# Float32r operand splits, with layer-norm work shared between the vector and GpSimd engines and statistics run one unit earlier

A Trainium2 kernel in raw Bass, reviewed for correctness before it was run.

## The reference

~~~python
import numpy as np
import jax
import jax.numpy as jnp
def _softmax(x, axis=-1):
    return jax.nn.softmax(x, axis=axis)
def _gelu(x):
    return jax.nn.gelu(x, approximate=True)
def _silu(x):
    return jax.nn.silu(x)
def _sigmoid(x):
    return jax.nn.sigmoid(x)
def _layernorm(x, axis=-1, eps=1e-5):
    m = jnp.mean(x, axis=axis, keepdims=True)
    v = jnp.var(x, axis=axis, keepdims=True)
    return (x - m) / jnp.sqrt(v + eps)
def _scatter_add(tgt, idx, src, axis=0):
    return tgt.at[idx].add(src)
def _segment_sum(src, seg, n):
    return jax.ops.segment_sum(src, seg, n)
kernel_name = 'mk_adj_preln_d1_adj_128_31e29c'
def setup_inputs(seed: int = 0):
    np.random.seed(seed)
    _w = jnp.asarray
    def _rec_inputs():
        import jax
        import jax.numpy as jnp
        _gk = jax.random.key(seed)
        x = -0.0002928 + 1 * jax.random.normal(jax.random.fold_in(_gk, 1), (8, 2048, 128), jnp.float32)
        _a = jax.random.bernoulli(jax.random.fold_in(_gk, 2), 0.00195312, (2048, 2048))
        _a = jnp.logical_or(_a, jnp.swapaxes(_a, -1, -2))
        _a = jnp.logical_or(_a, jnp.eye(2048, dtype=bool))
        _af = _a.astype(jnp.float32)
        _af = _af * jax.random.uniform(jax.random.fold_in(_gk, 3), (2048, 2048), jnp.float32, 0.05, 0.0846872)
        adj = _af
        return x, adj
    x, adj = _rec_inputs()
    def _L0_gnn_setup():
        import jax, jax.numpy as jnp
        import numpy as np
        from jax import lax
        CONV_ORDER = 3
        def _chebyshev(adj, x, order):
            def step(carry, _):
                nxt = jnp.einsum('ij,bjc->bic', adj, carry)
                return (nxt, nxt)
            _, xs = lax.scan(step, x, None, length=order)
            return jnp.moveaxis(xs, 0, -1)
        key = jax.random.key(seed)
        k1, k2, k3, k4 = jax.random.split(key, 4)
        B, E, C_in, C_out, K, n_adjs = (8, 4096, 128, 128, CONV_ORDER, 2)
        x_1 = jax.random.normal(k1, (B, E, C_in), dtype=jnp.float32)
        adj0 = jax.random.normal(k2, (E, E), dtype=jnp.float32) / np.sqrt(E)
        adj1 = jax.random.normal(k3, (E, E), dtype=jnp.float32) / np.sqrt(E)
        kdim = K * n_adjs + 1
        std = 1.414 * np.sqrt(2.0 / float((C_in + C_out) * kdim))
        weight_1 = std * jax.random.normal(k4, (C_in, C_out, kdim), dtype=jnp.float32)
        return {'x_1': x_1, 'adj0': adj0, 'adj1': adj1, 'weight_1': weight_1}
    _L0_gnn_all = _L0_gnn_setup()
    _L0_gnn_in = {k: v for k, v in _L0_gnn_all.items() if k in ('weight_1', )}
    del _L0_gnn_all
    return {
        "x": x,
        "adj": adj,
        "L0_gnn_weight_1": _L0_gnn_in["weight_1"],
    }
def reference(x, adj, L0_gnn_weight_1):
    import jax
    import jax.numpy as jnp
    def _L0_gnn_ref(x_1, adj0, adj1, weight_1):
        import jax, jax.numpy as jnp
        import numpy as np
        from jax import lax
        CONV_ORDER = 3
        def _chebyshev(adj, x, order):
            def step(carry, _):
                nxt = jnp.einsum('ij,bjc->bic', adj, carry)
                return (nxt, nxt)
            _, xs = lax.scan(step, x, None, length=order)
            return jnp.moveaxis(xs, 0, -1)
        parts = [x_1[..., None], _chebyshev(adj0, x_1, CONV_ORDER), _chebyshev(adj1, x_1, CONV_ORDER)]
        x_all = jnp.concatenate(parts, axis=3)
        y_1 = jnp.einsum('bnik,iok->bno', x_all, weight_1)
        return y_1
    h = jnp.maximum(_layernorm(x, axis=-1), 0.0)
    x = x + _L0_gnn_ref(h, adj, adj, L0_gnn_weight_1)
    return x
_drawn_inputs = setup_inputs
def setup_inputs(seed=0):
    import zlib
    import numpy as np
    out = dict(_drawn_inputs(seed))
    spreads = {}
    factors = {}
    for name, (base, spread) in spreads.items():
        noise = np.random.default_rng([zlib.crc32(name.encode()), seed]).standard_normal(out[name].shape)
        drawn = base * np.exp(spread * noise) if base else spread * noise
        out[name] = jnp.asarray(drawn.astype(out[name].dtype))
    for name, factor in factors.items():
        out[name] = (out[name] * factor).astype(out[name].dtype)
    return out
~~~

## The kernel before

This version passed the check below.

~~~python
from contextlib import ExitStack
import concourse.bass as bass
import concourse.mybir as mybir
P = 128
B, N, C = 8, 2048, 128
NB = N // P
HB = B // 2
W = HB * C
PW = W // 2
TERMS = 4
HOPS = 3
STAGES = 2 * HOPS
PAIRS = NB // 2
CH = NB * P // 2
EPS = 1e-5
F32 = mybir.dt.float32
F32R = mybir.dt.float32
ALU = mybir.AluOpType
ACT = mybir.ActivationFunctionType
def build(nc, x, adj, weight, out):
    ctx = ExitStack()
    with ctx:
        def sb(name, shape, dt=F32):
            return ctx.enter_context(nc.sbuf_tensor(name, shape, dt))
        def pb(name, shape):
            return ctx.enter_context(nc.psum_tensor(name, shape, F32))
        def sem(name):
            return ctx.enter_context(nc.semaphore(name))
        def sems(name):
            return [sem(f"{name}{slot}") for slot in range(2)]
        spill = nc.dram_tensor("y_spill", [2 * NB, P, 3 * W], F32, kind="Internal").ap()
        u_hi = sb("u_hi", [P, 2, NB, W], F32R)
        u_lo = sb("u_lo", [P, 2, NB, W], F32R)
        a_raw = sb("a_raw", [P, 2, CH])
        a_hi = sb("a_hi", [P, 2, NB * P], F32R)
        a_lo = sb("a_lo", [P, 2, NB * P], F32R)
        y_in = sb("y_in", [P, 2, W])
        x_res = sb("x_res", [P, 2, W])
        u_sum = sb("u_sum", [P, W])
        x_in = sb("x_in", [P, 2, W])
        x_norm = sb("x_norm", [P, 2, W])
        ht_hi = sb("ht_hi", [P, 2, PW], F32R)
        ht_lo = sb("ht_lo", [P, 2, PW], F32R)
        y_out = sb("y_out", [P, 2, 3 * W])
        v_hi = sb("v_hi", [P, TERMS * C], F32R)
        v_lo = sb("v_lo", [P, TERMS * C], F32R)
        ident = sb("ident", [P, P])
        bn = sb("bn", [P, HB, 6])
        mean_var = sb("mean_var", [P, HB, 2])
        std = sb("std", [P, HB])
        rstd = sb("rstd", [P, HB])
        eps = sb("eps", [P, 1])
        w_raw = y_out[:, 0, :]
        ps_hop = [pb(f"ps_hop{s}", [P, W]) for s in range(2)]
        ps_turn = [pb(f"ps_turn{s}", [P, 512]) for s in range(2)]
        ps_proj = [pb(f"ps_proj{s}", [P, 2, TERMS * C]) for s in range(2)]
        w_landed = sem("w_landed")
        w_summed = sem("w_summed")
        v_hi_ready = sem("v_hi_ready")
        v_ready = sem("v_ready")
        ident_zero = sem("ident_zero")
        ident_ready = sem("ident_ready")
        eps_ready = sem("eps_ready")
        x_landed = sems("x_landed")
        bn_ready = sem("bn_ready")
        stats_ready = sem("stats_ready")
        std_ready = sem("std_ready")
        rstd_ready = sem("rstd_ready")
        norm_ready = sems("norm_ready")
        turned = sems("turned")
        ht_hi_ready = sems("ht_hi_ready")
        ht_ready = sems("ht_ready")
        projected = sems("projected")
        proj_hi_ready = sems("proj_hi_ready")
        proj_ready = sems("proj_ready")
        spilled = sems("spilled")
        a_landed = sems("a_landed")
        a_hi_ready = sems("a_hi_ready")
        a_ready = sems("a_ready")
        hop_done = sems("hop_done")
        y_landed = sems("y_landed")
        res_landed = sems("res_landed")
        summed = sems("summed")
        u_hi_ready = sem("u_hi_ready")
        u_ready = sem("u_ready")
        out_ready = sems("out_ready")
        stored = sem("stored")
        def final(s):
            return s % HOPS == HOPS - 1
        def inner_before(s):
            return NB * (s - s // HOPS)
        def ds(start, size):
            return bass.ds(start, size)
        def rows(tensor, copy, ib):
            return tensor[:, copy, ds(ib, 1), :].rearrange("p a w -> p (a w)")
        def pair_rows(tensor, copy, ib, w):
            return tensor[:, copy, ds(ib, 1), w * PW:(w + 1) * PW].rearrange("p a (b c) -> p (a b) c", b=2)
        def pair_terms(v, w):
            return y_out[:, v, :].rearrange("p (k q b c) -> p k q b c", k=3, q=2, b=2)[:, :, w]
        block = ctx.enter_context(nc.Block())
        @block.sync
        def _(sp):
            def load_x(unit, v, turn):
                if turn is not None:
                    sp.wait_ge(norm_ready[v], turn)
                sp.dma_start(x_in[:, v, :], x[ds(unit, 1), :, :].rearrange("a p w -> (a p) w")
                             ).then_inc(x_landed[v], 16)
            def load_a(ib, u, turn):
                for c in range(2):
                    if turn is not None:
                        sp.wait_ge(a_ready[u], 2 * turn + c + 1)
                    sp.dma_start(a_raw[:, c, :],
                                 adj[ds(ib, 1), :, c * CH:(c + 1) * CH].rearrange("a p w -> (a p) w")
                                 ).then_inc(a_landed[c], 16)
            def load_y(s, ib, u):
                k = HOPS - 1 - s % HOPS
                unit = NB * (s // HOPS) + ib
                sp.dma_start(y_in[:, u, :],
                             spill[ds(unit, 1), :, k * W:(k + 1) * W].rearrange("a p w -> (a p) w")
                             ).then_inc(y_landed[u], 16)
                if final(s):
                    sp.dma_start(x_res[:, u, :], x[ds(unit, 1), :, :].rearrange("a p w -> (a p) w")
                                 ).then_inc(res_landed[u], 16)
            sp.dma_start(w_raw[:, 0:7 * C], weight).then_inc(w_landed, 16)
            load_x(0, 0, None)
            load_x(1, 1, None)
            load_a(0, 0, None)
            with sp.Fori(0, PAIRS) as i:
                for v in range(2):
                    load_x(2 * i + 2 + v, v, i + 1)
            for s in range(STAGES):
                n0 = PAIRS * s
                proj = s == HOPS - 1
                if s % HOPS == 0:
                    for v in range(2):
                        sp.wait_ge(spilled[v], 16 * PAIRS * (s // HOPS + 1))
                if s == 0:
                    load_y(s, 0, 0)
                if final(s):
                    sp.wait_ge(summed[1], n0)
                def turn(i, last):
                    n = n0 + i
                    for u in range(2):
                        if u == 0:
                            nxt = (s, 2 * i + 1)
                        elif not last:
                            nxt = (s, 2 * i + 2)
                        elif s < STAGES - 1:
                            nxt = (s + 1, 0)
                        else:
                            break
                        load_a(nxt[1], u, n)
                        if nxt[0] % HOPS == 0 and nxt[0] != s:
                            for v in range(2):
                                sp.wait_ge(spilled[v], 16 * PAIRS * (nxt[0] // HOPS + 1))
                        if final(s) and s == nxt[0]:
                            sp.wait_ge(out_ready[1 - u], PAIRS * (s // HOPS) + i + u)
                        elif not (u == 0 and isinstance(n, int) and n == 0):
                            sp.wait_ge(summed[1 - u], n + u)
                        load_y(*nxt, 1 - u)
                        if proj and not last:
                            load_x(NB + 2 * i + 2 + u, u, PAIRS + i + 1)
                with sp.Fori(0, PAIRS - 1) as i:
                    turn(i, False)
                turn(PAIRS - 1, True)
        @block.gpsimd
        def _(pool):
            nc.gpsimd.memset(ident[:], 0.0).then_inc(ident_zero, 1)
            nc.gpsimd.memset(eps[:], EPS).then_inc(eps_ready, 1)
            pool.wait_ge(ident_zero, 1)
            nc.gpsimd.affine_select(out=ident[:], in_=ident[:], compare_op=ALU.not_equal, fill=1.0,
                                    base=0, pattern=[[-1, P]], channel_multiplier=1
                                    ).then_inc(ident_ready, 1)
            def store_y(unit, v):
                for w in range(2):
                    pool.wait_ge(proj_hi_ready[w], unit + 1)
                pool.dma_start(spill[ds(unit, 1), :, :].rearrange("a p w -> (a p) w"),
                               y_out[:, v, :]).then_inc(spilled[v], 16)
            def store_out(unit, u, m):
                pool.wait_ge(out_ready[u], m + 1)
                pool.dma_start(out[ds(unit, 1), :, :].rearrange("a p w -> (a p) w"),
                               u_sum[:]).then_inc(stored, 16)
            with pool.Fori(0, PAIRS) as i:
                for v in range(2):
                    store_y(2 * i + v, v)
            with pool.Fori(0, PAIRS) as i:
                for v in range(2):
                    store_out(2 * i + v, v, i)
                    store_y(NB + 2 * i + v, v)
            with pool.Fori(0, PAIRS) as i:
                for v in range(2):
                    store_out(NB + 2 * i + v, v, PAIRS + i)
            pool.wait_ge(stored, 16 * 2 * NB)
        @block.tensor
        def _(pe):
            def turn_pair(w, unit, v, turn):
                pe.wait_ge(norm_ready[v], turn + 1)
                pe.wait_ge(ht_ready[w], unit)
                for b in range(2):
                    last = nc.tensor.transpose(ps_turn[w][:, b * P:(b + 1) * P],
                                               x_norm[:, v, w * PW + b * C:w * PW + (b + 1) * C], ident[:])
                last.then_inc(turned[w], 1)
            def project(w, unit):
                pe.wait_ge(ht_ready[w], unit + 1)
                pe.wait_ge(proj_ready[w], unit)
                for b in range(2):
                    cols = slice(b * P, (b + 1) * P)
                    for n, (h, v) in enumerate(((ht_hi, v_lo), (ht_hi, v_hi), (ht_lo, v_hi))):
                        last = nc.tensor.matmul(ps_proj[w][:, b, :], h[:, w, cols], v[:],
                                                start=n == 0, stop=n == 2)
                last.then_inc(projected[w], 1)
            def hop(s, u, n):
                r = s % 2
                pe.wait_ge(summed[u], n)
                for jb in range(NB):
                    if jb in (0, NB // 2):
                        pe.wait_ge(a_ready[u], 2 * n + 1 + jb // (NB // 2))
                    if jb in (0, NB - 2, NB - 1):
                        rows = NB - 2 if jb == 0 else jb + 1
                        if s % HOPS:
                            pe.wait_ge(u_ready, inner_before(s) - NB + rows)
                        else:
                            for w in range(2):
                                pe.wait_ge(proj_ready[w], NB * (s // HOPS) + rows)
                    cols = slice(jb * P, (jb + 1) * P)
                    nc.tensor.matmul(ps_hop[u][:], a_hi[:, u, cols], u_lo[:, r, jb, :],
                                     start=jb == 0, stop=False)
                    nc.tensor.matmul(ps_hop[u][:], a_hi[:, u, cols], u_hi[:, r, jb, :],
                                     start=False, stop=False)
                    last = nc.tensor.matmul(ps_hop[u][:], a_lo[:, u, cols], u_hi[:, r, jb, :],
                                            start=False, stop=jb == NB - 1)
                last.then_inc(hop_done[u], 1)
            pe.wait_ge(ident_ready, 1)
            turn_pair(0, 0, 0, 0)
            pe.wait_ge(v_ready, 1)
            with pe.Fori(0, PAIRS) as i:
                for v in range(2):
                    unit = 2 * i + v
                    turn_pair(1, unit, v, i)
                    project(0, unit)
                    turn_pair(0, unit + 1, 1 - v, i + v)
                    project(1, unit)
            for s in range(STAGES):
                if s != HOPS - 1:
                    with pe.Fori(0, PAIRS) as i:
                        for u in range(2):
                            hop(s, u, PAIRS * s + i)
                    continue
                turn_pair(1, NB, 0, PAIRS)
                def turn(i, last):
                    for u in range(2):
                        unit = NB + 2 * i + u
                        hop(s, u, PAIRS * s + i)
                        for w in range(2):
                            project(w, unit)
                        if not (last and u == 1):
                            for w in range(2):
                                turn_pair(w, unit + 1, 1 - u, PAIRS + i + u)
                with pe.Fori(0, PAIRS - 1) as i:
                    turn(i, False)
                turn(PAIRS - 1, True)
        @block.scalar
        def _(act):
            def relu_turned(w, unit):
                act.wait_ge(turned[w], unit + 1)
                act.wait_ge(projected[w], unit)
                nc.scalar.activation(ht_hi[:, w, :], ps_turn[w][:, 0:PW], ACT.Relu
                                     ).then_inc(ht_hi_ready[w], 1)
            def std_dev(unit):
                act.wait_ge(stats_ready, unit + 1)
                nc.scalar.activation(std[:], mean_var[:, :, 1], ACT.Sqrt, bias=eps[:]
                                     ).then_inc(std_ready, 1)
            def proj_hi(write, ib, w, unit, v, turn):
                act.wait_ge(projected[w], unit + 1)
                nc.scalar.activation(pair_rows(u_hi, write, ib, w), ps_proj[w][:, :, 3 * C:4 * C], ACT.Copy)
                act.wait_ge(spilled[v], 16 * turn)
                nc.scalar.activation(pair_terms(v, w), ps_proj[w][:, :, 0:3 * C].rearrange(
                    "p b (k c) -> p k b c", k=3), ACT.Copy).then_inc(proj_hi_ready[w], 1)
            def split_hi(u, n):
                act.wait_ge(hop_done[u], n)
                for c in range(2):
                    blocks = 2 * n + u + 1
                    act.wait_ge(a_landed[c], 16 * blocks)
                    nc.scalar.activation(a_hi[:, u, c * CH:(c + 1) * CH], a_raw[:, c, :], ACT.Copy
                                         ).then_inc(a_hi_ready[u], 1)
            def hop_hi(s, u, n, ib):
                act.wait_ge(summed[u], n + 1)
                nc.scalar.activation(rows(u_hi, (s + 1) % 2, ib), u_sum[:], ACT.Copy
                                     ).then_inc(u_hi_ready, 1)
            act.wait_ge(eps_ready, 1)
            std_dev(0)
            act.wait_ge(w_summed, 1)
            nc.scalar.activation(v_hi[:], w_raw[:, 0:TERMS * C], ACT.Copy).then_inc(v_hi_ready, 1)
            relu_turned(0, 0)
            std_dev(1)
            def project_turn(i):
                for v in range(2):
                    unit = 2 * i + v
                    relu_turned(1, unit)
                    proj_hi(0, unit, 0, unit, v, i)
                    relu_turned(0, unit + 1)
                    std_dev(unit + 2)
                    proj_hi(0, unit, 1, unit, v, i)
            with act.Fori(0, PAIRS // 2) as i:
                project_turn(i)
            split_hi(0, 0)
            with act.Fori(PAIRS // 2, PAIRS) as i:
                project_turn(i)
            for s in range(STAGES):
                proj = s == HOPS - 1
                if proj:
                    relu_turned(1, NB)
                def turn(i, last):
                    n = PAIRS * s + i
                    for u in range(2):
                        ib = 2 * i + u
                        unit = NB + ib
                        end = last and u == 1
                        if not (s == STAGES - 1 and end):
                            split_hi(1 - u, n + u)
                        if proj and not last:
                            std_dev(unit + 2)
                        if not final(s):
                            hop_hi(s, u, n, ib)
                        if proj:
                            for w in range(2):
                                proj_hi((s + 1) % 2, ib, w, unit, u, PAIRS + i)
                            if not end:
                                for w in range(2):
                                    relu_turned(w, unit + 1)
                if final(s):
                    with act.Fori(0, PAIRS - 1) as i:
                        turn(i, False)
                    turn(PAIRS - 1, True)
                else:
                    with act.Fori(0, PAIRS) as i:
                        turn(i, False)
        @block.vector
        def _(dve):
            def batch_stats(unit, v, turn):
                dve.wait_ge(x_landed[v], 16 * (turn + 1))
                dve.wait_ge(stats_ready, unit)
                for b in range(HB):
                    last = nc.vector.bn_stats(bn[:, b, :], x_in[:, v, b * C:(b + 1) * C])
                last.then_inc(bn_ready, 1)
            def mean_and_var():
                for b in range(HB):
                    last = nc.vector.bn_aggr(mean_var[:, b, :], bn[:, b, :])
                last.then_inc(stats_ready, 1)
            def normalise(unit, v, turn):
                dve.wait_ge(std_ready, unit + 1)
                dve.wait_ge(norm_ready[1 - v], turn + v)
                nc.vector.reciprocal(rstd[:], std[:]).then_inc(rstd_ready, 1)
                if not (isinstance(turn, int) and turn == 0):
                    dve.wait_ge(turned[1], unit - 1)
                dve.wait_ge(rstd_ready, unit + 1)
                for b in range(HB):
                    cols = slice(b * C, (b + 1) * C)
                    last = nc.vector.tensor_scalar(x_norm[:, v, cols], x_in[:, v, cols],
                                                   mean_var[:, b, 0:1], rstd[:, b:b + 1],
                                                   ALU.subtract, ALU.mult)
                last.then_inc(norm_ready[v], 1)
            def turned_lo(w, unit):
                dve.wait_ge(ht_hi_ready[w], unit + 1)
                nc.vector.scalar_tensor_tensor(out=ht_lo[:, w, :], in0=ps_turn[w][:, 0:PW], scalar=0.0,
                                               in1=ht_hi[:, w, :].bitcast(F32), op0=ALU.max,
                                               op1=ALU.subtract).then_inc(ht_ready[w], 1)
            def proj_lo(write, ib, w, unit):
                dve.wait_ge(proj_hi_ready[w], unit + 1)
                nc.vector.tensor_tensor(pair_rows(u_lo, write, ib, w), ps_proj[w][:, :, 3 * C:4 * C],
                                        pair_rows(u_hi, write, ib, w).bitcast(F32), ALU.subtract
                                        ).then_inc(proj_ready[w], 1)
            def split_lo(u, n):
                for c in range(2):
                    cols = slice(c * CH, (c + 1) * CH)
                    dve.wait_ge(a_hi_ready[u], 2 * n + c + 1)
                    nc.vector.tensor_tensor(a_lo[:, u, cols], a_raw[:, c, :],
                                            a_hi[:, u, cols].bitcast(F32), ALU.subtract
                                            ).then_inc(a_ready[u], 1)
            def hop_sum(s, u, n, ib):
                dve.wait_ge(hop_done[u], n + 1)
                dve.wait_ge(y_landed[u], 16 * (n + 1))
                if final(s):
                    dve.wait_ge(stored, 16 * (NB * (s // HOPS) + ib))
                else:
                    dve.wait_ge(u_ready, inner_before(s) + ib)
                nc.vector.tensor_tensor(u_sum[:], ps_hop[u][:], y_in[:, u, :], ALU.add
                                        ).then_inc(summed[u], 1)
                if final(s):
                    m = n - PAIRS * s + PAIRS * (s // HOPS)
                    dve.wait_ge(res_landed[u], 16 * (m + 1))
                    dve.wait_ge(summed[u], n + 1)
                    nc.vector.tensor_tensor(u_sum[:], u_sum[:], x_res[:, u, :], ALU.add
                                            ).then_inc(out_ready[u], 1)
                else:
                    dve.wait_ge(u_hi_ready, inner_before(s) + ib + 1)
                    nc.vector.tensor_tensor(rows(u_lo, (s + 1) % 2, ib), u_sum[:],
                                            rows(u_hi, (s + 1) % 2, ib).bitcast(F32), ALU.subtract
                                            ).then_inc(u_ready, 1)
            batch_stats(0, 0, 0)
            dve.wait_ge(bn_ready, 1)
            mean_and_var()
            dve.wait_ge(w_landed, 16)
            nc.vector.tensor_tensor(w_raw[:, C:4 * C], w_raw[:, C:4 * C], w_raw[:, 4 * C:7 * C], ALU.add
                                    ).then_inc(w_summed, 1)
            normalise(0, 0, 0)
            batch_stats(1, 1, 0)
            dve.wait_ge(bn_ready, 2)
            dve.wait_ge(norm_ready[0], 1)
            mean_and_var()
            dve.wait_ge(v_hi_ready, 1)
            nc.vector.tensor_tensor(v_lo[:], w_raw[:, 0:4 * C], v_hi[:].bitcast(F32), ALU.subtract
                                    ).then_inc(v_ready, 1)
            turned_lo(0, 0)
            normalise(1, 1, 0)
            def project_turn(i):
                for v in range(2):
                    unit = 2 * i + v
                    batch_stats(unit + 2, v, i + 1)
                    dve.wait_ge(bn_ready, unit + 3)
                    dve.wait_ge(norm_ready[1 - v], i + 1 + v)
                    turned_lo(1, unit)
                    proj_lo(0, unit, 0, unit)
                    mean_and_var()
                    turned_lo(0, unit + 1)
                    normalise(unit + 2, v, i + 1)
                    proj_lo(0, unit, 1, unit)
            with dve.Fori(0, PAIRS // 2) as i:
                project_turn(i)
            split_lo(0, 0)
            with dve.Fori(PAIRS // 2, PAIRS) as i:
                project_turn(i)
            for s in range(STAGES):
                proj = s == HOPS - 1
                if final(s):
                    dve.wait_ge(u_ready, inner_before(s))
                if s == HOPS:
                    dve.wait_ge(stored, 16 * NB)
                if proj:
                    turned_lo(1, NB)
                def turn(i, last):
                    n = PAIRS * s + i
                    for u in range(2):
                        ib = 2 * i + u
                        unit = NB + ib
                        end = last and u == 1
                        if proj and not last:
                            batch_stats(unit + 2, u, PAIRS + i + 1)
                            dve.wait_ge(bn_ready, unit + 3)
                            dve.wait_ge(norm_ready[1 - u], PAIRS + i + 1 + u)
                        if not (s == STAGES - 1 and end):
                            split_lo(1 - u, n + u)
                        if proj and not last:
                            mean_and_var()
                            normalise(unit + 2, u, PAIRS + i + 1)
                        hop_sum(s, u, n, ib)
                        if proj:
                            for w in range(2):
                                proj_lo((s + 1) % 2, ib, w, unit)
                            if not end:
                                for w in range(2):
                                    turned_lo(w, unit + 1)
                if final(s):
                    with dve.Fori(0, PAIRS - 1) as i:
                        turn(i, False)
                    turn(PAIRS - 1, True)
                else:
                    with dve.Fori(0, PAIRS) as i:
                        turn(i, False)
def kernel(x, adj, L0_gnn_weight_1):
    import numpy as np
    import concourse.bacc as bacc
    from concourse.bass_utils import run_bass_kernel_spmd
    x_units = np.ascontiguousarray(
        x.reshape(2, HB, NB, P, C).transpose(0, 2, 3, 1, 4)).reshape(2 * NB, P, W)
    panels = np.ascontiguousarray(
        adj.reshape(NB, P, NB, P).transpose(0, 3, 2, 1)).reshape(NB, P, NB * P)
    weight = np.ascontiguousarray(L0_gnn_weight_1.transpose(0, 2, 1)).reshape(C, 7 * C)
    nc = bacc.Bacc("TRN2", target_bir_lowering=False, num_devices=1)
    arrays = {"x_units": x_units, "panels": panels, "weight": weight}
    args = [nc.dram_tensor(name, a.shape, F32, kind="ExternalInput").ap() for name, a in arrays.items()]
    out = nc.dram_tensor("out", (2 * NB, P, W), F32, kind="ExternalOutput").ap()
    build(nc, *args, out)
    got = run_bass_kernel_spmd(nc, [arrays], core_ids=[0]).results[0]["out"]
    return got.reshape(2, NB, P, HB, C).transpose(0, 3, 1, 2, 4).reshape(B, N, C)
~~~

## The change

The version makes the hi/lo operand pairs real float32r tensors, so each matmul is three reduced-precision products whose errors cancel. It takes load off the vector engine: GpSimd normalises batches 2 and 3 of each unit and computes the low part of the first adjacency block. Statistics for a unit are computed one unit ahead of its normalisation, and both 256-column halves are transposed one unit ahead of their projection. A dummy square root at the start brings the activation table in early.

~~~diff
--- before.py
+++ after.py
@@ -13,9 +13,9 @@
 PAIRS = NB // 2
 CH = NB * P // 2
 EPS = 1e-5
 F32 = mybir.dt.float32
-F32R = mybir.dt.float32
+F32R = mybir.dt.float32r
 ALU = mybir.AluOpType
 ACT = mybir.ActivationFunctionType
 def build(nc, x, adj, weight, out):
     ctx = ExitStack()
@@ -49,8 +49,9 @@
         mean_var = sb("mean_var", [P, HB, 2])
         std = sb("std", [P, HB])
         rstd = sb("rstd", [P, HB])
         eps = sb("eps", [P, 1])
+        eps_std = sb("eps_std", [P, 1])
         w_raw = y_out[:, 0, :]
         ps_hop = [pb(f"ps_hop{s}", [P, W]) for s in range(2)]
         ps_turn = [pb(f"ps_turn{s}", [P, 512]) for s in range(2)]
         ps_proj = [pb(f"ps_proj{s}", [P, 2, TERMS * C]) for s in range(2)]
@@ -66,8 +67,10 @@
         stats_ready = sem("stats_ready")
         std_ready = sem("std_ready")
         rstd_ready = sem("rstd_ready")
         norm_ready = sems("norm_ready")
+        centred = sem("centred")
+        norm2_ready = sems("norm2_ready")
         turned = sems("turned")
         ht_hi_ready = sems("ht_hi_ready")
         ht_ready = sems("ht_ready")
         projected = sems("projected")
@@ -102,8 +105,9 @@
         def _(sp):
             def load_x(unit, v, turn):
                 if turn is not None:
                     sp.wait_ge(norm_ready[v], turn)
+                    sp.wait_ge(norm2_ready[v], turn)
                 sp.dma_start(x_in[:, v, :], x[ds(unit, 1), :, :].rearrange("a p w -> (a p) w")
                              ).then_inc(x_landed[v], 16)
             def load_a(ib, u, turn):
                 for c in range(2):
@@ -120,15 +124,16 @@
                              ).then_inc(y_landed[u], 16)
                 if final(s):
                     sp.dma_start(x_res[:, u, :], x[ds(unit, 1), :, :].rearrange("a p w -> (a p) w")
                                  ).then_inc(res_landed[u], 16)
+            load_x(0, 0, None)
             sp.dma_start(w_raw[:, 0:7 * C], weight).then_inc(w_landed, 16)
-            load_x(0, 0, None)
             load_x(1, 1, None)
             load_a(0, 0, None)
             with sp.Fori(0, PAIRS) as i:
                 for v in range(2):
                     load_x(2 * i + 2 + v, v, i + 1)
+            load_x(NB + 2, 0, PAIRS + 1)
             for s in range(STAGES):
                 n0 = PAIRS * s
                 proj = s == HOPS - 1
                 if s % HOPS == 0:
@@ -137,14 +142,14 @@
                 if s == 0:
                     load_y(s, 0, 0)
                 if final(s):
                     sp.wait_ge(summed[1], n0)
-                def turn(i, last):
+                def turn(i, rest):
                     n = n0 + i
                     for u in range(2):
                         if u == 0:
                             nxt = (s, 2 * i + 1)
-                        elif not last:
+                        elif rest:
                             nxt = (s, 2 * i + 2)
                         elif s < STAGES - 1:
                             nxt = (s + 1, 0)
                         else:
@@ -157,13 +162,15 @@
                             sp.wait_ge(out_ready[1 - u], PAIRS * (s // HOPS) + i + u)
                         elif not (u == 0 and isinstance(n, int) and n == 0):
                             sp.wait_ge(summed[1 - u], n + u)
                         load_y(*nxt, 1 - u)
-                        if proj and not last:
-                            load_x(NB + 2 * i + 2 + u, u, PAIRS + i + 1)
-                with sp.Fori(0, PAIRS - 1) as i:
-                    turn(i, False)
-                turn(PAIRS - 1, True)
+                        if proj and (rest > 1 or (rest == 1 and u == 0)):
+                            load_x(NB + 2 * i + 3 + u, 1 - u, PAIRS + i + 1 + u)
+                ahead = 2 if proj else 1
+                with sp.Fori(0, PAIRS - ahead) as i:
+                    turn(i, ahead)
+                for rest in reversed(range(ahead)):
+                    turn(PAIRS - 1 - rest, rest)
         @block.gpsimd
         def _(pool):
             nc.gpsimd.memset(ident[:], 0.0).then_inc(ident_zero, 1)
             nc.gpsimd.memset(eps[:], EPS).then_inc(eps_ready, 1)
@@ -179,23 +186,58 @@
             def store_out(unit, u, m):
                 pool.wait_ge(out_ready[u], m + 1)
                 pool.dma_start(out[ds(unit, 1), :, :].rearrange("a p w -> (a p) w"),
                                u_sum[:]).then_inc(stored, 16)
-            with pool.Fori(0, PAIRS) as i:
-                for v in range(2):
+            def normalise(unit, v, turn):
+                cols = slice(PW, 2 * PW)
+                by_batch = "p (b c) -> p b c"
+                x_batches = x_in[:, v, cols].rearrange(by_batch, b=2)
+                norm_batches = x_norm[:, v, cols].rearrange(by_batch, b=2)
+                if not (isinstance(turn, int) and turn == 0):
+                    pool.wait_ge(turned[1], unit - 1)
+                pool.wait_ge(rstd_ready, unit + 1)
+                nc.gpsimd.tensor_tensor(norm_batches, x_batches,
+                                        mean_var[:, 2:4, 0:1].to_broadcast([P, 2, C]),
+                                        ALU.subtract).then_inc(centred, 1)
+                pool.wait_ge(centred, unit + 1)
+                nc.gpsimd.tensor_tensor(norm_batches, norm_batches,
+                                        rstd[:, 2:4].rearrange("p (b a) -> p b a", a=1).to_broadcast([P, 2, C]),
+                                        ALU.mult).then_inc(norm2_ready[v], 1)
+            def first_split_lo():
+                for c in range(2):
+                    cols = slice(c * CH, (c + 1) * CH)
+                    pool.wait_ge(a_hi_ready[0], c + 1)
+                    nc.gpsimd.tensor_tensor(a_lo[:, 0, cols], a_raw[:, c, :],
+                                            a_hi[:, 0, cols].bitcast(F32), ALU.subtract
+                                            ).then_inc(a_ready[0], 1)
+            def project_turn(i):
+                for v in range(2):
+                    normalise(2 * i + v + 2, v, i + 1)
                     store_y(2 * i + v, v)
-            with pool.Fori(0, PAIRS) as i:
-                for v in range(2):
+            normalise(0, 0, 0)
+            normalise(1, 1, 0)
+            with pool.Fori(0, PAIRS // 2) as i:
+                project_turn(i)
+            first_split_lo()
+            with pool.Fori(PAIRS // 2, PAIRS) as i:
+                project_turn(i)
+            def last_hop_turn(i, last):
+                for v in range(2):
+                    if not last:
+                        normalise(NB + 2 * i + v + 2, v, PAIRS + i + 1)
                     store_out(2 * i + v, v, i)
                     store_y(NB + 2 * i + v, v)
+            with pool.Fori(0, PAIRS - 1) as i:
+                last_hop_turn(i, False)
+            last_hop_turn(PAIRS - 1, True)
             with pool.Fori(0, PAIRS) as i:
                 for v in range(2):
                     store_out(NB + 2 * i + v, v, PAIRS + i)
             pool.wait_ge(stored, 16 * 2 * NB)
         @block.tensor
         def _(pe):
             def turn_pair(w, unit, v, turn):
-                pe.wait_ge(norm_ready[v], turn + 1)
+                pe.wait_ge((norm_ready, norm2_ready)[w][v], turn + 1)
                 pe.wait_ge(ht_ready[w], unit)
                 for b in range(2):
                     last = nc.tensor.transpose(ps_turn[w][:, b * P:(b + 1) * P],
                                                x_norm[:, v, w * PW + b * C:w * PW + (b + 1) * C], ident[:])
@@ -231,23 +273,21 @@
                                             start=False, stop=jb == NB - 1)
                 last.then_inc(hop_done[u], 1)
             pe.wait_ge(ident_ready, 1)
             turn_pair(0, 0, 0, 0)
+            turn_pair(1, 0, 0, 0)
             pe.wait_ge(v_ready, 1)
             with pe.Fori(0, PAIRS) as i:
                 for v in range(2):
-                    unit = 2 * i + v
-                    turn_pair(1, unit, v, i)
-                    project(0, unit)
-                    turn_pair(0, unit + 1, 1 - v, i + v)
-                    project(1, unit)
+                    for w in range(2):
+                        turn_pair(w, 2 * i + v + 1, 1 - v, i + v)
+                        project(w, 2 * i + v)
             for s in range(STAGES):
                 if s != HOPS - 1:
                     with pe.Fori(0, PAIRS) as i:
                         for u in range(2):
                             hop(s, u, PAIRS * s + i)
                     continue
-                turn_pair(1, NB, 0, PAIRS)
                 def turn(i, last):
                     for u in range(2):
                         unit = NB + 2 * i + u
                         hop(s, u, PAIRS * s + i)
@@ -287,40 +327,39 @@
                 act.wait_ge(summed[u], n + 1)
                 nc.scalar.activation(rows(u_hi, (s + 1) % 2, ib), u_sum[:], ACT.Copy
                                      ).then_inc(u_hi_ready, 1)
             act.wait_ge(eps_ready, 1)
+            nc.scalar.activation(eps_std[:], eps[:], ACT.Sqrt)
             std_dev(0)
             act.wait_ge(w_summed, 1)
             nc.scalar.activation(v_hi[:], w_raw[:, 0:TERMS * C], ACT.Copy).then_inc(v_hi_ready, 1)
+            std_dev(1)
             relu_turned(0, 0)
-            std_dev(1)
+            relu_turned(1, 0)
             def project_turn(i):
                 for v in range(2):
                     unit = 2 * i + v
-                    relu_turned(1, unit)
-                    proj_hi(0, unit, 0, unit, v, i)
-                    relu_turned(0, unit + 1)
                     std_dev(unit + 2)
-                    proj_hi(0, unit, 1, unit, v, i)
+                    for w in range(2):
+                        relu_turned(w, unit + 1)
+                        proj_hi(0, unit, w, unit, v, i)
             with act.Fori(0, PAIRS // 2) as i:
                 project_turn(i)
             split_hi(0, 0)
             with act.Fori(PAIRS // 2, PAIRS) as i:
                 project_turn(i)
             for s in range(STAGES):
                 proj = s == HOPS - 1
-                if proj:
-                    relu_turned(1, NB)
                 def turn(i, last):
                     n = PAIRS * s + i
                     for u in range(2):
                         ib = 2 * i + u
                         unit = NB + ib
                         end = last and u == 1
+                        if proj and not last:
+                            std_dev(unit + 2)
                         if not (s == STAGES - 1 and end):
                             split_hi(1 - u, n + u)
-                        if proj and not last:
-                            std_dev(unit + 2)
                         if not final(s):
                             hop_hi(s, u, n, ib)
                         if proj:
                             for w in range(2):
@@ -346,16 +385,19 @@
             def mean_and_var():
                 for b in range(HB):
                     last = nc.vector.bn_aggr(mean_var[:, b, :], bn[:, b, :])
                 last.then_inc(stats_ready, 1)
+            def for_mean_and_var(unit, v, turn):
+                dve.wait_ge(bn_ready, unit + 1)
+                dve.wait_ge(norm_ready[1 - v], turn + v)
+                dve.wait_ge(norm2_ready[1 - v], turn + v)
             def normalise(unit, v, turn):
                 dve.wait_ge(std_ready, unit + 1)
-                dve.wait_ge(norm_ready[1 - v], turn + v)
                 nc.vector.reciprocal(rstd[:], std[:]).then_inc(rstd_ready, 1)
                 if not (isinstance(turn, int) and turn == 0):
-                    dve.wait_ge(turned[1], unit - 1)
+                    dve.wait_ge(turned[0], unit - 1)
                 dve.wait_ge(rstd_ready, unit + 1)
-                for b in range(HB):
+                for b in range(2):
                     cols = slice(b * C, (b + 1) * C)
                     last = nc.vector.tensor_scalar(x_norm[:, v, cols], x_in[:, v, cols],
                                                    mean_var[:, b, 0:1], rstd[:, b:b + 1],
                                                    ALU.subtract, ALU.mult)
@@ -403,71 +445,67 @@
             dve.wait_ge(w_landed, 16)
             nc.vector.tensor_tensor(w_raw[:, C:4 * C], w_raw[:, C:4 * C], w_raw[:, 4 * C:7 * C], ALU.add
                                     ).then_inc(w_summed, 1)
             normalise(0, 0, 0)
-            batch_stats(1, 1, 0)
-            dve.wait_ge(bn_ready, 2)
-            dve.wait_ge(norm_ready[0], 1)
-            mean_and_var()
             dve.wait_ge(v_hi_ready, 1)
             nc.vector.tensor_tensor(v_lo[:], w_raw[:, 0:4 * C], v_hi[:].bitcast(F32), ALU.subtract
                                     ).then_inc(v_ready, 1)
+            batch_stats(1, 1, 0)
+            for_mean_and_var(1, 1, 0)
+            mean_and_var()
             turned_lo(0, 0)
             normalise(1, 1, 0)
+            batch_stats(2, 0, 1)
+            for_mean_and_var(2, 0, 1)
+            turned_lo(1, 0)
+            mean_and_var()
             def project_turn(i):
                 for v in range(2):
                     unit = 2 * i + v
-                    batch_stats(unit + 2, v, i + 1)
-                    dve.wait_ge(bn_ready, unit + 3)
-                    dve.wait_ge(norm_ready[1 - v], i + 1 + v)
-                    turned_lo(1, unit)
-                    proj_lo(0, unit, 0, unit)
-                    mean_and_var()
                     turned_lo(0, unit + 1)
                     normalise(unit + 2, v, i + 1)
+                    proj_lo(0, unit, 0, unit)
+                    batch_stats(unit + 3, 1 - v, i + 1 + v)
+                    for_mean_and_var(unit + 3, 1 - v, i + 1 + v)
+                    turned_lo(1, unit + 1)
+                    mean_and_var()
                     proj_lo(0, unit, 1, unit)
-            with dve.Fori(0, PAIRS // 2) as i:
-                project_turn(i)
-            split_lo(0, 0)
-            with dve.Fori(PAIRS // 2, PAIRS) as i:
+            with dve.Fori(0, PAIRS) as i:
                 project_turn(i)
             for s in range(STAGES):
                 proj = s == HOPS - 1
                 if final(s):
                     dve.wait_ge(u_ready, inner_before(s))
                 if s == HOPS:
                     dve.wait_ge(stored, 16 * NB)
-                if proj:
-                    turned_lo(1, NB)
-                def turn(i, last):
+                def turn(i, rest):
                     n = PAIRS * s + i
                     for u in range(2):
                         ib = 2 * i + u
                         unit = NB + ib
-                        end = last and u == 1
-                        if proj and not last:
-                            batch_stats(unit + 2, u, PAIRS + i + 1)
-                            dve.wait_ge(bn_ready, unit + 3)
-                            dve.wait_ge(norm_ready[1 - u], PAIRS + i + 1 + u)
+                        end = rest == 0 and u == 1
+                        stats = proj and (rest > 1 or (rest == 1 and u == 0))
+                        if proj and rest:
+                            normalise(unit + 2, u, PAIRS + i + 1)
+                        if stats:
+                            batch_stats(unit + 3, 1 - u, PAIRS + i + 1 + u)
+                            for_mean_and_var(unit + 3, 1 - u, PAIRS + i + 1 + u)
                         if not (s == STAGES - 1 and end):
                             split_lo(1 - u, n + u)
-                        if proj and not last:
+                        if stats:
                             mean_and_var()
-                            normalise(unit + 2, u, PAIRS + i + 1)
                         hop_sum(s, u, n, ib)
                         if proj:
                             for w in range(2):
                                 proj_lo((s + 1) % 2, ib, w, unit)
                             if not end:
                                 for w in range(2):
                                     turned_lo(w, unit + 1)
-                if final(s):
-                    with dve.Fori(0, PAIRS - 1) as i:
-                        turn(i, False)
-                    turn(PAIRS - 1, True)
-                else:
-                    with dve.Fori(0, PAIRS) as i:
-                        turn(i, False)
+                ahead = 2 if proj else 1 if final(s) else 0
+                with dve.Fori(0, PAIRS - ahead) as i:
+                    turn(i, max(ahead, 1))
+                for rest in reversed(range(ahead)):
+                    turn(PAIRS - 1 - rest, rest)
 def kernel(x, adj, L0_gnn_weight_1):
     import numpy as np
     import concourse.bacc as bacc
     from concourse.bass_utils import run_bass_kernel_spmd
~~~

## The check

The check is the build for the chip, then a run in the instruction-level simulator with its race detector on. The run must end, and the outputs must be finite and agree with the reference within bounds. The ways it can end:

A. it passes
B. a data race: two accesses to the same memory (SBUF, PSUM or DRAM) that nothing orders, a PSUM bank conflict among them
C. a semaphore race: a wait that different increments can meet, or an increment or clear that is not ordered with a wait and can change what the wait sees
D. deadlock or hang: instructions wait on each other for ever, whether the build finds the cycle, the simulator stops, or the run times out
E. NaN or inf turns up in an output or on the way
F. wrong values: finite, but they differ from the reference by more than the check allows
G. a read of memory that was never written or still holds another tile's data, or an access out of bounds
H. the build refuses the kernel: no space, an operand or instruction that the hardware rules do not allow, or a check of the builder such as low-precision accumulation
I. the chip stops the program with an error

## The review, before the run

**Normalisation buffers (most rewritten).** `x_norm[v]` now has two writers on disjoint columns: DVE on 0:256, Pool on 256:512.
- PE waits on `(norm_ready, norm2_ready)[w][v]`, so each transpose half waits for its own writer.
- On reuse, DVE waits `turned[0] >= unit-1` and Pool waits `turned[1] >= unit-1`. Both mean that unit-2 has been transposed.
- Pool's second operation reads what its first wrote, and `pool.wait_ge(centred, unit + 1)` separates them. Pool visits units 0, 1, 2..17, 18..31 in order, so the count is exact.

**`mean_var`, `rstd`, `std`.** The wait dropped from DVE `normalise` moved into `for_mean_and_var`, which also waits on `norm2_ready`.
- For unit+3 in slot 1-v with turn i+1+v it waits `norm_ready[v] >= i+2`. That is exactly unit+2 finished, for DVE and for Pool.
- The next `bn_aggr`, `Sqrt` and `reciprocal` all follow that point, so none overwrites a value still being read.

**`x_in`.** `load_x` waits on both norm semaphores.
- The extra load is unit 18, slot 0, turn 9. It needs 9 completions in slot 0, which means unit 16.
- Stage 2 loads 19..30 in six loop trips and 31 in `turn(6, 1)`.
- Slot 0 totals 16 loads. Slot 1 also totals 16, and `batch_stats(31)` waits for 256. These agree.
- Pool has no `x_landed` wait, but `rstd_ready` reaches it through the DVE statistics, which waited.

**Trip counts.** DVE `normalise` covers 0, 1, 2..17 and 18..31. Statistics cover 0..2, 3..18 and 19..31. `std_dev` covers 0..31. The removed `turn_pair(1, NB)`, `relu_turned(1, NB)` and `turned_lo(1, NB)` are now the loop's last unit+1 = 16.

**Deadlock, first phase.** Pool normalises unit+2 before storing unit. That needs ACT's `std_dev(unit+2)` at the head of its iteration, and `turned_lo(0, unit+1)`, which depends on the first relu. Neither needs `store_y(unit)`; `proj_hi` needs only the store of unit-2.

**Deadlock, stage 2.** DVE's `batch_stats(unit+3)` waits for an SP load. In the u=0 half that load sits behind `out_ready[1] >= i` and `a_ready[0]` for n, both produced in DVE's previous turn. In the u=1 half it sits behind `out_ready[0] >= i+1` and `a_ready[1]`, both produced in u=0 of the same turn. Pool's preceding `store_y(unit-1)` needs only the previous sub-turn's `proj_hi`. No cycle.

**`a_ready[0]`, now incremented by two engines.** Pool makes counts 1 and 2. DVE's first increment needs `a_hi_ready[0] >= 3`, hence ACT's `split_hi(0, 1)`, hence `hop_done[0] >= 1`. PE reached that only after waiting for counts 1 and 2. The increments are totally ordered. SP reloads `a_raw` only after these counts.

**PSUM.** Eight banks as before. `ps_turn[w]` is rewritten after `ht_ready[w]` and `ps_proj[w]` after `proj_ready[w]`. ACT then DVE read each in sequence.

**Space.** About 206.7 KiB per partition. `eps_std` adds four bytes and fits the roughly 208 KiB which the Trainium skill's SBUF page gives as usable. It is written once and never read.

**Dtypes.** Both operands of each split matmul are float32r, and no DMA touches a float32r tensor, so no cast arises. Subtractions read the rounded high part through `.bitcast(F32)`. The transposes stay fp32.

**Numerics.** Dropping lo×lo costs about the square of the rounding step. Pool's subtract-then-multiply equals the DVE formula. `mean_var[:, 2:4, 0:1]` is the mean of batches 2 and 3, matching columns 256:512.

**Least trust.** `first_split_lo`: a GpSimd `tensor_tensor` with a float32r output, together with the mixed-engine semaphore. The ordering closes; whether the build accepts that output dtype on GpSimd is not shown by any line.

Chances: A 86%, B 4%, C 2%, D 2%, E 0.5%, F 2%, G 0.5%, H 2.5%, I 0.5%.
Forecast: A.

## The result

The version passed the check.

## Which parts matter

Each of these was run through the same check:

- the change without its part at lines 161 to 242 (from `if proj and not last:`) of the kernel before: was refused by the build ("IndexError: For AP AP { tensor: Py(0x7effc34fb560), offset: Int(0), ap: BoxedI64Pairs([[262144, 16], [2048, 128], [1, 2048]]), const_val: None, runtime_checks: RuntimeChecks(None), dep_tracking_offset: None }, index DynSlice(start=16, size=1, step=1), with start_max=16, for dimension 0 is out of range [0, 16). This range may be overly conservative - you can refine it with nc.s_assert_within/ge/le() /   line 104, in build: @block.sync /   line 170, in _: turn(PAIRS - 1, True)")
- the change without its part at lines 414 to 469 (from `turned_lo(0, 0)`) of the kernel before: deadlocked ("DeadlockException: Deadlock detected! / simulate(): machine quiescent with 12 timeline(s) still parked — deadlock: /   core 0 I-1844: parked on SemWait { wait: SyncWait { sync_type: semaphore, id: 110, ant_name: Some("stats_ready"), wait_mode: sem_ge_imm, wait_value: Some(2), wait_reg: None }, receive_overhead_ns: 8 }")

## Why

**Unit 1's statistics in the prologue.** ACT now issues `std_dev(1)` before `relu_turned(0, 0)`. `std_dev(1)` waits for `stats_ready` 2, which only DVE's second `mean_and_var()` supplies. DVE issues `batch_stats(1, 1, 0)`, `for_mean_and_var(1, 1, 0)` and `mean_and_var()` before `turned_lo(0, 0)`, so the count arrives without the relu.

The second run bears on this: with DVE's part from `turned_lo(0, 0)` left out, something stayed parked on `stats_ready` 2. The likely reading is that the moved statistics of unit 1 fell out with that part. DVE then stands at `turned_lo(0, 0)`, waiting for ACT's relu. That relu is behind ACT's `std_dev(1)`, which waits for a count that DVE never makes. The message names neither the engine nor the exact lines left out.

**Shared `mean_var` and `rstd`.** Two engines normalise from them now. `for_mean_and_var(unit + 3, 1 - v, i + 1 + v)` waits for `norm_ready[v]` and `norm2_ready[v]` at i + 2, which means unit+2 finished on both engines. The next `bn_aggr`, and through `stats_ready` and `std_ready` the next `Sqrt` and `reciprocal`, come after that. Without the `norm2_ready` wait, DVE could overwrite means that Pool is still reading (not run).

**Pool's order in stage 2.** `last_hop_turn` normalises before `store_out`. In the same half-turn, except the one that normalises unit 31, DVE waits for that `norm2_ready` before its `hop_sum`, and only `hop_sum` raises the `out_ready` that `store_out` needs. With `store_out` first, Pool would wait for DVE's `hop_sum` while DVE, earlier in its own order, waited for Pool's normalisation (not run).

**The load of unit 18.** DVE's last trip of the projection loop, at its second unit (15), calls `batch_stats(18, 0, 9)`. SP issues `load_x(NB + 2, 0, PAIRS + 1)` before the stages. Left to stage 2, that load would sit behind hops which need DVE to have left the projection loop (not run). After it, six loop trips load 19 to 30 and `turn(6, 1)` loads 31, so each slot gets 16 loads.

**The changed flag.** SP's and DVE's `turn` now take a count `rest`, which is 0 for a last turn that is set apart, not a "last" flag. With one part left out, SP's new body met the old call `turn(PAIRS - 1, True)`. `elif rest:` then chose block 2·7 + 2 = 16, and the build refused index 16 of 16. The shipped call sites pass 1 and 0, or 2, 1 and 0; DVE's stages that are not final pass 1 on every trip.

**`x_norm` and `x_in`.** The engines write disjoint columns. PE picks the matching semaphore with `(norm_ready, norm2_ready)[w][v]`. Before rewriting, DVE waits for `turned[0]` and Pool for `turned[1]`. `load_x` waits for both norm semaphores. `centred` orders Pool's two operations.

**`a_ready[0]` from two engines.** Pool makes counts 1 and 2. DVE's first increment needs `a_hi_ready[0]` 3, hence `hop_done[0]` 1, hence a hop that already waited for counts 1 and 2.

**Weights inside `y_out`.** `w_raw` is `y_out[:, 0, :]`. PE waits for `v_ready` before its first projection, so ACT's first spill copy comes after the last read of the weights.

**Numbers.** Three products per matmul keep the hi and lo parts. The bound held with real float32r, and the build accepted Pool's float32r output. The runs do not separate the dtype change from the reordering, and the part covering Pool's new work failed through the SP flag alone. They therefore say nothing about Pool's waits one by one. No run shows whether the version is faster.

## On a chip

The pass leaves open whether the chip rounds float32r writes and products as the simulator does; nothing shown settles that. It also does not show the timing of Pool's two-input operations beside DVE's: the Trainium skill's SBUF page says that a DVE instruction with two SBUF inputs and a GpSimd instruction that reads SBUF exclude each other, and the code issues both kinds in the same phases.

## The review in hindsight

The forecast was right. The deciding step was the count for `for_mean_and_var`: "exactly unit+2 finished, for DVE and for Pool". It closes the reuse of `mean_var` and `rstd`, which the new sharing had put at risk, and that of `std`. The stage-2 deadlock trace also matches the code, half-turn by half-turn.

There are two gaps. The prologue was not traced in order: ACT's `std_dev(1)` moved ahead of `relu_turned(0, 0)`, which is safe only because DVE finishes unit 1's statistics before `turned_lo(0, 0)`. The run without DVE's part deadlocked on `stats_ready` 2, so that place deserved a line. The change of `last` to `rest` was covered only through trip counts, not as a flag whose sense had turned round. The least-trusted place, Pool's float32r output, proved acceptable to the build.

## What to carry to other kernels

When one engine's program is reordered, write the new order of every partner beside it, prologue included; the run without DVE's part deadlocked on a statistics count in the prologue. When a flag becomes a count, check the body and all its call sites together, because `True` passed to the new body sent the index past the end. Where a second engine takes over part of a job, look for its completion semaphore in each wait that used to cover the whole job.
